# A change to a kernel

A Trainium2 kernel in raw Bass. Each change is traced through the code before it is run; then its result is given, and at the end why.

## The inputs

From the reference program:

~~~python
kernel_name = 'mk_flamingo_gated_d2_seqx_r4_f7f0a2'
~~~

The reference program's inputs, by name, type and shape:

~~~text
x: float32 [8, 256, 256]
ctx_1024: float32 [8, 120, 256]
mask_Bx1x1xS2_ff0: float32 [8, 1, 1, 120]
g_xattn: float32 [2]
g_ffn: float32 [2]
L0_xattn_Wq: float32 [256, 256]
L0_xattn_bq: float32 [256]
L0_xattn_Wk: float32 [256, 256]
L0_xattn_bk: float32 [256]
L0_xattn_Wv: float32 [256, 256]
L0_xattn_bv: float32 [256]
L0_xattn_Wo: float32 [256, 256]
L0_xattn_bo: float32 [256]
L0_ffn_router_w: float32 [256, 8]
L0_ffn_w_gate: float32 [8, 256, 688]
L0_ffn_w_up: float32 [8, 256, 688]
L0_ffn_w_down: float32 [8, 688, 256]
L1_xattn_Wq: float32 [256, 256]
L1_xattn_bq: float32 [256]
L1_xattn_Wk: float32 [256, 256]
L1_xattn_bk: float32 [256]
L1_xattn_Wv: float32 [256, 256]
L1_xattn_bv: float32 [256]
L1_xattn_Wo: float32 [256, 256]
L1_xattn_bo: float32 [256]
L1_ffn_router_w: float32 [8, 256]
L1_ffn_w1_all: float32 [8, 256, 256]
L1_ffn_w2_all: float32 [8, 256, 256]
~~~

## The kernel

This version passes the check below. Parts that the changes do not touch are left out, as marked.

~~~python
from contextlib import ExitStack
import concourse.bass as bass
from concourse import mybir
F32 = mybir.dt.float32
BF16 = mybir.dt.bfloat16
I32 = mybir.dt.int32
U32 = mybir.dt.uint32
ALU = mybir.AluOpType
ACT = mybir.ActivationFunctionType
X = mybir.AxisListType.X
P = 128
NEG = -1000000000.0
def need(eng, sem, value):
    if not isinstance(value, int) or value > 0:
        eng.wait_ge(sem, value)
def apart(eng, passed, *waits):
    for sem, v in waits:
        need(eng, sem, v)
    if any(not isinstance(v, int) for _, v in waits):
        eng.sem_inc(passed, 1)
def flamingo_kernel(nc, x, ctx_rows, mask, g_xattn, g_ffn, attn_w, attn_b, router_w, experts, out):
    NB, S, D = x.shape
    K = ctx_rows.shape[1]
    H = 16
    DH = D // H
    HP = P // DH
    KT = D // P
    NT = NB * S // P
    QT = S // P
    NE = router_w[0].shape[1]
    TOPK = 2
    CH = 4 * K
    HID = [experts[0][0].shape[2], experts[1][0].shape[2]]
    KD = [-(-h // P) for h in HID]
    MAX_BLOCKS = (NT * P * TOPK + NE * (P - 1)) // P
    REGION = NT * P + P
    UPW = [2 * HID[0], HID[1]]
    EW = [KT * UPW[l] + KD[l] * D for l in range(2)]
    U3 = 3
    assert MAX_BLOCKS % U3 == 0 and QT == 2 and KT == 2
    xs_dram = nc.dram_tensor("xs_dram", [NE * REGION, D], F32, kind="Internal").ap()
    ys_dram = nc.dram_tensor("ys_dram", [MAX_BLOCKS * P, D], F32, kind="Internal").ap()
    es = ExitStack()
    with es:
        def sb(name, shape, dt=F32):
            return es.enter_context(nc.sbuf_tensor(name, shape, dt))
        def sem(name):
            return es.enter_context(nc.semaphore(name))
# ... lines 49 to 55 left out
        bv = sb("bv", [P, 2, D])
        bo = sb("bo", [P, 2, D])
        gates = sb("gates", [P, 4])
        tg = sb("tg", [P, 4])
        mask3 = sb("mask3", [P, NB, K], BF16)
        ctx_sb = sb("ctx_sb", [P, D])
        ctxT = sb("ctxT", [P, KT, K])
        kT = sb("kT", [P, KT, K])
        v_tmp = sb("v_tmp", [P, D])
        v_pad = sb("v_pad", [P, H, 4 * DH])
        xn1 = sb("xn1", [P, QT, D])
        xn1T = sb("xn1T", [P, KT, S])
        qT = sb("qT", [P, KT, S])
        pT = sb("pT", [P, 2, 4 * P])
        rsums = sb("rsums", [P, KT, 2, P])
        cT = sb("cT", [P, KT, P])
        xn2 = sb("xn2", [P, QT, D])
        share = sb("share", [P, 3968])
        s_sb = share[:, 0:2 * HP * K].rearrange("p (h n) -> p h n", h=2)
        kbd = share[:, 2 * HP * K:4 * HP * K].rearrange("p (m h k) -> p m h k", m=2, h=HP)
        xg = share[:, 0:768].rearrange("p (u d) -> p u d", u=U3)
        xgT = share[:, 768:1024].rearrange("p (k n) -> p k n", k=KT)
        act_sb = share[:, 1024:1712]
        h_sb = share[:, 1712:2400]
# ... lines 80 to 82 left out
        p_buf = w_all[:, (NE - 1) * EW[0]:(NE - 1) * EW[0] + 2 * H * K].rearrange("p (q n) -> p q n", q=2)
# ... lines 84 to 117 left out
        be = sb("be", [P, MAX_BLOCKS])
# ... lines 119 to 126 left out
        ident = sb("ident", [P, P])
# ... lines 128 to 137 left out
        ps = es.enter_context(nc.psum_tensor("ps", [P, 8, 512], F32))
# ... lines 139 to 147 left out
        D_ga = sem("results_gathered")
        D_out = [sem(f"out_stored{i}") for i in range(2)]
        C_g = sem("consts_pool")
        C_v = sem("consts_vector")
        C_a = sem("gates_ready")
        p_k, p_xnT, p_q, p_v, p_ctx = (sem(n) for n in ("k_psum", "xn1T_psum", "q_psum", "v_psum", "ctxT_psum"))
        p_s, p_t, p_pv, p_o = (sem(n) for n in ("scores_psum", "probsT_psum", "ctx_chunk_psum", "o_psum"))
        p_x2, p_lg, p_rk = (sem(n) for n in ("xn2T_psum", "logits_psum", "rank_psum"))
        a_k, a_xnT, a_q, a_ctx = (sem(n) for n in ("k_sb_ready", "xn1T_ready", "q_ready", "ctxT_ready"))
        a_t, a_exp, a_x2, a_lg = (sem(n) for n in ("probsT_ready", "exp_ready", "xn2T_ready", "logits_ready"))
        d_v, d_max, d_sub, d_c = (sem(n) for n in ("v_ready", "max_ready", "shifted_ready", "cT_ready"))
        d_o, d_res, d_st2, d_mv2, d_xn2 = (sem(n) for n in ("o_read", "residual_ready", "stats2_ready", "meanvar2_ready", "xn2_ready"))
        d_st1, d_mv1, d_xn1 = (sem(n) for n in ("stats1_ready", "meanvar1_ready", "xn1_ready"))
        d_r1, d_mask, d_rk, d_slot, d_cum = (sem(n) for n in ("route_step", "mask_ready", "rank_read", "slots_ready", "cum_ready"))
        d_r2 = sem("route2_step")
        d_keep = sem("batch_kept")
        d_f = sem("final_route_step")
        d_rs = sem("inverse_sums_ready")
        d_m = sem("mask_split_step")
        d_tm = sem("top_max_ready")
        d_comb, d_c1, d_yn = (sem(n) for n in ("combined", "combine_step", "gather_index_ready"))
        g_kbd, g_ve2, g_rs2, g_ve1, g_rs1, g_vp = (sem(n) for n in (
            "kbd_ready", "vareps2", "rstd2_ready", "vareps1", "rstd1_ready", "vpad_ready"))
        f_cnt = sem("count_psum")
        f_exp = sem("top_exp_ready")
        b_x, b_up, b_h, b_hT, b_y = (sem(n) for n in ("blkT_psum", "up_psum", "h_used", "hT_psum", "y_psum"))
        e_x, e_act, e_hT, e_hTv, e_y, e_h = (sem(n) for n in ("blkT_ready", "act_ready", "hT_ready_a", "hT_ready_v", "y_ready", "h_ready"))
# ... lines 175 to 177 left out
        NSMALL = 2 * 5 + 3
        def run_steps(eng, l, step):
            step(-1, False, True, True, False)
            step(0, True, True, True, False)
            step(1, True, True, True, True)
            with eng.Fori(2, NB - 2) as b:
                step(b, True, True, True, True)
            step(NB - 2, True, True, False, True)
            step(NB - 1, True, False, False, True)
            step(NB, False, False, False, True)
        def run_blocks(eng, l, step):
            for j in range(U3 + 1):
                step(j, j % U3, (j - 1) // U3, j == 0, False)
            with eng.Fori(1, (MAX_BLOCKS - U3) // U3) as i:
                for u in range(U3):
                    step(U3 * i + (1 + u), (1 + u) % U3, i, False, False)
            for j in (MAX_BLOCKS - 2, MAX_BLOCKS - 1):
                step(j, j % U3, (j - 1) // U3, False, j == MAX_BLOCKS - 1)
        UP = [[(0, 0, 344), (1, HID[0], 344), (2, 344, 344), (3, HID[0] + 344, 344)], [(0, 0, HID[1])]]
        DOWN = [[(c, min(P, HID[l] - c * P)) for c in range(KD[l])] for l in range(2)]
        @block.sync
        def _(sp):
            xv = x.rearrange("b (t p) d -> p (b t) d", p=P)
            def load_ctx(l, b):
                sp.dma_start(ctx_sb[0:K, :], ctx_rows[b % NB if isinstance(b, int) else b, :, :]).then_inc(L_ctx, 16)
            def load_att(l):
                for i in (1, 0, 2, 3):
                    sp.dma_start(w_att[:, i, :, :], attn_w[l][i].rearrange("(k p) n -> p k n", p=P)).then_inc(L_w, 16)
            sp.dma_start(x_sb[:, 0:2, :], xv[:, 0:2, :]).then_inc(L_x[0], 16)
            sp.dma_start(ctx_sb[0:K, :], ctx_rows[0, :, :]).then_inc(L_ctx, 16)
            load_att(0)
            for l in range(2):
                q_b, k_b, v_b, o_b = attn_b[l]
                sp.dma_start(bq[:, l, :], q_b).then_inc(L_small, 16)
                sp.dma_start(bk[:, l, :], k_b).then_inc(L_small, 16)
                sp.dma_start(bv[:, l, :], v_b.unsqueeze(0).to_broadcast([P, D])).then_inc(L_small, 16)
                sp.dma_start(bo[:, l, :], o_b.unsqueeze(0).to_broadcast([P, D])).then_inc(L_small, 16)
                sp.dma_start(wr[:, l, :, :], router_w[l].rearrange("(k p) n -> p k n", p=P)).then_inc(L_small, 16)
            sp.dma_start(mask_bc, mask.unsqueeze(0).to_broadcast([P, NB, K])).then_inc(L_small, 16)
            sp.dma_start(gates[:, 0:2], g_xattn.unsqueeze(0).to_broadcast([P, 2])).then_inc(L_small, 16)
            sp.dma_start(gates[:, 2:4], g_ffn.unsqueeze(0).to_broadcast([P, 2])).then_inc(L_small, 16)
            for i, (a, z) in enumerate(((2, 4), (4, 8), (8, 16))):
                sp.dma_start(x_sb[:, a:z, :], xv[:, a:z, :]).then_inc(L_x[i + 1], 16)
            for l in range(2):
                with sp.Fori(1, NB) as b:
                    sp.wait_ge(p_ctx, NB * l + b)
                    sp.dma_start(ctx_sb[0:K, :], ctx_rows[bass.ds(b, 1), :, :].rearrange("b k d -> (b k) d")).then_inc(L_ctx, 16)
                sp.wait_ge(p_ctx, NB * (l + 1))
                if l == 0:
                    sp.dma_start(ctx_sb[0:K, :], ctx_rows[0, :, :]).then_inc(L_ctx, 16)
                    sp.wait_ge(p_o, NT)
                    load_att(1)
                sp.wait_ge(D_sc, 16 * TOPK * NT * (l + 1))
                sp.wait_ge(D_pad, 16 * NE * (l + 1))
                sp.wait_ge(d_f, 16 + 22 * l)
                def load_block(j, u):
                    J = MAX_BLOCKS * l + j
                    if not (isinstance(j, int) and j < U3):
                        sp.wait_ge(b_x, J - U3 + 1)
                    row = sp.value_load(xrow_i[0:1, bass.ds(j, 1)], min_val=0, max_val=NE * REGION - P)
                    sp.dma_start(xg[:, u, :], xs_dram[bass.ds(row, P), :]).then_inc(L_xg[u], 16)
                def store_block(j, u):
                    J = MAX_BLOCKS * l + j
                    sp.wait_ge(e_y, J + 1)
                    sp.dma_start(ys_dram[bass.ds(j * P, P), :], y_sb[:, u, :]).then_inc(D_y[u], 16)
                for j in range(U3):
                    load_block(j, j)
                with sp.Fori(1, MAX_BLOCKS // U3) as i:
                    for u in range(U3):
                        load_block(U3 * i + u, u)
                        store_block(U3 * i + (u - U3), u)
                for j in range(MAX_BLOCKS - U3, MAX_BLOCKS):
                    store_block(j, j % U3)
            ov = out.rearrange("b (t p) d -> p b t d", p=P)
            for b in range(NB):
                sp.wait_ge(d_comb, NT + 2 * (b + 1))
                sp.dma_start(ov[:, b, :, :], x_sb[:, 2 * b:2 * b + 2, :]).then_inc(D_out[b % 2], 16)
            sp.wait_ge(D_out[0], 16 * NB // 2)
            sp.wait_ge(D_out[1], 16 * NB // 2)
        @block.gpsimd
        def _(g):
            g.memset(ident[:], 0.0).then_inc(C_g, 1)
            g.memset(hmask[:], 1.0).then_inc(C_g, 1)
            g.memset(tri[:], 1.0).then_inc(C_g, 1)
            g.memset(ones[:], 1.0).then_inc(C_g, 1)
            g.memset(lower[:], 1.0).then_inc(C_g, 1)
            g.memset(mhalf[:], -0.5).then_inc(C_g, 1)
            g.wait_ge(C_g, 6)
            g.affine_select(out=ident[:], in_=ident[:], compare_op=ALU.not_equal, fill=1.0, base=0,
                            pattern=[[-1, P]], channel_multiplier=1).then_inc(C_g, 1)
            g.affine_select(out=hmask[:], in_=hmask[:], compare_op=ALU.is_ge, fill=0.0, base=0,
                            pattern=[[-DH, HP]], channel_multiplier=1).then_inc(C_g, 1)
            g.wait_ge(C_g, 8)
            g.affine_select(out=hmask[:], in_=hmask[:], compare_op=ALU.is_ge, fill=0.0, base=DH - 1,
                            pattern=[[DH, HP]], channel_multiplier=-1).then_inc(C_g, 1)
            g.affine_select(out=tri[:], in_=tri[:], compare_op=ALU.is_ge, fill=0.0, base=-1,
                            pattern=[[1, P]], channel_multiplier=-1).then_inc(C_g, 1)
            g.affine_select(out=lower[:], in_=lower[:], compare_op=ALU.is_ge, fill=0.0, base=-1,
                            pattern=[[1, NE], [-1, NE]], channel_multiplier=0).then_inc(C_g, 1)
            def ramp(t, n, step, base, per):
                return g.iota(t, pattern=[[step, n]], base=base, channel_multiplier=per,
                              allow_small_or_imprecise_dtypes=True)
            ramp(iota8[:], NE, 1, 0, 0)
            ramp(eR[:], NE, REGION, 0, 0)
            ramp(padbase[:], NE, REGION, 0, 1)
            ramp(thr[:], NT, P, 0, 0).then_inc(C_g, 1)
            ramp(jrow[:], MAX_BLOCKS, 1, 0, 0).then_inc(C_g, 1)
            g.memset(v_pad[:], 0.0).then_inc(C_g, 1)
            g.wait_ge(C_g, 14)
            for s in range(2):
                g.memset(v_pad[:, s::2, (2 + s) * DH:(3 + s) * DH], 1.0).then_inc(C_g, 1)
            def rstd(mv, ve, out_, ready, s_ve, v_ve, s_out):
                g.tensor_scalar(ve, mv, 1e-5, None, ALU.add).then_inc(s_ve, 1)
                g.wait_ge(s_ve, v_ve)
                g.tensor_tensor(out_, ve, ready, ALU.pow).then_inc(s_out, 1)
            for l in range(2):
                def ln1_rstd(B):
                    apart(g, g_passed, (d_mv1, 2 * B + 2))
                    rstd(mv1[:, :, 1], ve1[:], rstd1[:], mhalf[:], g_ve1, B + 1, g_rs1)
                def gather(B):
                    apart(g, g_passed, (d_yn, B + 1))
                    for t in range(2):
                        for k in range(TOPK):
                            g.indirect_dma_start(yg[:, 0, t, k, :], None, ys_dram,
                                                 bass.IndirectOffsetOnAxis(ap=ynow[:, t, k:k + 1], axis=0)
                                                 ).then_inc(D_ga, 16)
                def ln2_rstd(U, qt):
                    apart(g, g_passed, (d_mv2, U + 1))
                    rstd(mv2[:, qt, 1:2], ve2[:, qt:qt + 1], rstd2[:, qt:qt + 1], mhalf[:, 0:1], g_ve2, U + 1, g_rs2)
# ... lines 307 to 311 left out
                def step(b, cur, nxt, nn, prev):
                    B = NB * l + b
                    if nxt:
                        g.wait_ge(a_k, B + 2)
                        if cur:
                            g.wait_ge(p_s, 4 * B + 4)
                        g.tensor_tensor(kbd, kT[:, :, :].unsqueeze(2).to_broadcast([P, KT, HP, K]),
                                        hmask[:, :].unsqueeze(1).unsqueeze(3).to_broadcast([P, KT, HP, K]),
                                        ALU.mult).then_inc(g_kbd, 1)
                    if cur:
                        ln2_rstd(2 * B, 0)
                    if nn and l == 1:
                        gather(b + 2)
                    if prev:
                        apart(g, g_passed, (d_slot, B))
                        for t in range(2):
                            for k in range(TOPK):
                                g.indirect_dma_start(xs_dram, bass.IndirectOffsetOnAxis(ap=slot_now[:, t, k:k + 1], axis=0),
                                                     xn1[:, t, :], None).then_inc(D_sc, 16)
                    if cur:
                        ln2_rstd(2 * B + 1, 1)
                    if nxt:
                        apart(g, g_passed, (d_v, B + 2), (p_pv, 8 * B + 8 if cur else 0))
                        for s in range(2):
                            i = g.tensor_copy(v_pad[0:K, s::2, s * DH:(s + 1) * DH],
                                              v_tmp[0:K, :].rearrange("p (g s d) -> p s g d", s=2, d=DH)[:, s, :, :])
                        i.then_inc(g_vp, 1)
                    if nn:
                        ln1_rstd(B + 2)
# ... lines 341 to 357 left out
        def _(a):
# ... lines 359 to 379 left out
            for l in range(2):
                def ctx_evac(B):
                    a.wait_ge(p_ctx, B + 1)
                    if not (isinstance(B, int) and B == 0):
                        a.wait_ge(p_v, B)
                    a.copy(ctxT[:, :, :], ps[:, 7, 0:KT * K].rearrange("p (k n) -> p k n", k=KT)).then_inc(a_ctx, 1)
                def t_evac(U, c):
                    a.wait_ge(p_t, 4 * U + c + 1)
                    need(a, p_pv, 4 * U + c - 1)
                    a.copy(pT[0:K, c % 2, :], ps[0:K, 4 + c % 2, :]).then_inc(a_t, 1)
                def exp(U, qt, h):
                    a.wait_ge(d_sub, 2 * U + h + 1)
                    need(a, p_t, 4 * U - 4)
                    a.activation(p_buf[:, qt, h * HP * K:(h + 1) * HP * K], s_sb[:, h, :], ACT.Exp).then_inc(a_exp, 1)
                def x2_evac(U):
                    a.wait_ge(p_x2, U + 1)
                    need(a, p_lg, U)
                    a.copy(xn2T[:, :, :], ps[:, 7, 0:KT * P].rearrange("p (k n) -> p k n", k=KT)).then_inc(a_x2, 1)
                def lg_evac(U, B, qt):
                    a.wait_ge(p_lg, U + 1)
                    need(a, d_mask, B)
                    a.copy(logits[:, qt, :], ps[:, 7, 0:NE]).then_inc(a_lg, 1)
                ctx_evac(NB * l)
                def step(b, cur, nxt, nn, prev):
                    B = NB * l + b
                    U = 2 * B
                    if cur:
                        t_evac(U, 0)
                        t_evac(U, 1)
                    if nxt:
                        a.wait_ge(p_k, B + 2)
                        need(a, g_kbd, B + 1)
                        for m in range(KT):
                            i = a.activation(kT[:, m, :], ps[:, 7, m * K:(m + 1) * K], ACT.Identity, bias=bk[:, l, m:m + 1])
                        i.then_inc(a_k, 1)
                    if cur:
                        t_evac(U, 2)
                    if nxt:
                        a.wait_ge(p_xnT, B + 2)
                        need(a, p_q, B + 1)
                        a.copy(xn1T[:, :, :], ps[:, 7, :].rearrange("p (k n) -> p k n", k=KT)).then_inc(a_xnT, 1)
                    if cur:
                        t_evac(U, 3)
                    if nxt:
                        a.wait_ge(p_q, B + 2)
                        need(a, p_s, 4 * B + 4)
                        for m in range(KT):
                            i = a.activation(qT[:, m, :], ps[:, 7, m * S:(m + 1) * S], ACT.Identity,
                                             bias=bq4[:, l, m:m + 1], scale=0.25)
                        i.then_inc(a_q, 1)
                    if cur:
                        exp(U + 1, 1, 1)
                    if prev:
                        x2_evac(U - 1)
                        lg_evac(U - 1, B - 1, 1)
                    if nxt:
                        exp(U + 2, 0, 0)
                    if cur:
                        t_evac(U + 1, 0)
                        t_evac(U + 1, 1)
                    if nxt:
                        exp(U + 2, 0, 1)
                    if cur:
                        t_evac(U + 1, 2)
                        x2_evac(U)
                        t_evac(U + 1, 3)
                        lg_evac(U, B, 0)
                    if nxt:
                        exp(U + 3, 1, 0)
                    if nn:
                        ctx_evac(B + 2)
                run_steps(a, l, step)
                if l == 0:
                    a.wait_ge(p_t, 4 * NT)
                    a.wait_ge(p_lg, NT)
                    load_experts(0, [NE - 1])
                a.wait_ge(d_f, 17 + 22 * l)
                a.activation(top8[:, :, :], top8[:, :, :], ACT.Exp).then_inc(f_exp, 1)
                def blk(j, u, i, first, last):
                    J = MAX_BLOCKS * l + j
# ... lines 460 to 471 left out
                    n = min(4, KD[l])
                    a.copy(hT[:, 0:n, :], ps[:, 4, 0:n * P].rearrange("p (c n) -> p c n", c=n)).then_inc(e_hT, 1)
                run_blocks(a, l, blk)
                if l == 0:
# ... lines 476 to 478 left out
        def _(v):
            v.memset(cumb[:], 0.0).then_inc(C_v, 1)
            v.wait_ge(L_small, 16 * NSMALL)
            v.tensor_scalar(mask_bc, mask_bc, NEG, None, ALU.mult).then_inc(C_v, 1)
            v.memset(mask3[:], 0.0).then_inc(C_v, 1)
            v.wait_ge(C_a, 2)
            for l in range(2):
                v.tensor_scalar(bo[:, l, :], bo[:, l, :], tg[:, l:l + 1], None, ALU.mult).then_inc(C_v, 1)
            v.wait_ge(C_v, 5)
            for part in range(3):
# ... lines 489 to 492 left out
                v.wait_ge(d_m, 3 * part + 3)
            v.wait_ge(C_g, 14)
            for l in range(2):
                F = 22 * l
                def ln1_stats(B, b, loaded=None):
                    if loaded is not None:
                        v.wait_ge(loaded, 16)
                    for t in range(2):
                        v.bn_stats(st1[:, t, :], x_sb[:, 2 * b + t, :] if isinstance(b, int) else
                                   x_sb[:, bass.ds(2 * b + t, 1), :]).then_inc(d_st1, 1)
                    for t in range(2):
                        apart(v, d_passed, (d_st1, 2 * B + t + 1))
                        v.bn_aggr(mv1[:, t, :], st1[:, t, :]).then_inc(d_mv1, 1)
                def ln1_apply(B, b):
                    v.wait_ge(g_rs1, B + 1)
                    v.wait_ge(d_mv1, 2 * B + 2)
                    need(v, p_xnT, B)
                    need(v, D_sc, 64 * (B - 2))
                    for t in range(2):
                        i = v.tensor_scalar(xn1[:, t:t + 1, :], x_sb[:, bass.ds(2 * b + t, 1), :], mv1[:, t, 0:1],
                                            rstd1[:, t:t + 1], ALU.subtract, ALU.mult)
                    i.then_inc(d_xn1, 1)
                def combine(B, b):
                    v.wait_ge(D_ga, 64 * (B + 1))
                    for k in range(TOPK):
                        for t in range(2):
                            if k:
                                v.wait_ge(d_c1, 2 * B + t + 1)
                            xt = x_sb[:, bass.ds(2 * b + t, 1), :]
                            v.scalar_tensor_tensor(
                                out=xt, in0=yg[:, 0, t, k:k + 1, :], scalar=wcomb[:, bass.ds(2 * b + t, 1), k:k + 1].rearrange("p a b -> p (a b)"),
                                in1=xt, op0=ALU.mult, op1=ALU.add).then_inc(d_comb if k else d_c1, 1)
                def next_index(B, b):
                    apart(v, d_passed, (D_ga, 64 * B))
                    v.tensor_copy(ynow[:, :, :], yslot[:, bass.ds(2 * b, 2), :]).then_inc(d_yn, 1)
                def shift(U, h):
                    v.wait_ge(p_s, 2 * U + h + 1)
                    sps = ps[:, 2 * h:2 * h + 2, 0:CH].rearrange("p c (h k) -> p c h k", h=4)
                    s4 = s_sb[:, h, :].rearrange("p (c h k) -> p c h k", c=2, h=4)
                    m4 = mx[:, h, :].rearrange("p (c h) -> p c h", c=2)
                    need(v, a_exp, 2 * U + h - 1)
                    v.tensor_reduce(m4, sps, X, ALU.max).then_inc(d_max, 1)
                    v.wait_ge(d_max, 2 * U + h + 1)
                    v.tensor_tensor(s4, sps, m4.unsqueeze(3).to_broadcast([P, 2, 4, K]),
                                    ALU.subtract).then_inc(d_sub, 1)
                def divide(U):
                    v.wait_ge(p_pv, 4 * U + 4)
                    need(v, d_c, U)
                    both = ps[:, 6, :].rearrange("p (k g q) -> p k g q", k=KT, g=2)
                    for r0 in (0, 64):
                        v.reciprocal(rsums[r0:r0 + 32, :, :, :], both[r0 + 32:r0 + 64, :, :, :]).then_inc(d_rs, 1)
                    need(v, p_o, U)
                    v.wait_ge(d_rs, 2 * U + 2)
                    for g4 in range(4):
                        r0 = 64 * (g4 % 2)
                        i = v.tensor_tensor(cT[32 * g4:32 * g4 + 32, :, :], both[r0:r0 + 32, :, g4 // 2, :],
                                            rsums[r0:r0 + 32, :, g4 // 2, :], ALU.mult)
                    i.then_inc(d_c, 1)
                def residual(U, T, qt):
                    v.wait_ge(p_o, U + 1)
                    xt = x_sb[:, bass.ds(T, 1), :]
                    v.scalar_tensor_tensor(out=xt, in0=ps[:, 7, 0:D].unsqueeze(1), scalar=tg[:, l:l + 1], in1=xt,
                                           op0=ALU.mult, op1=ALU.add).then_inc(d_o, 1)
                    v.wait_ge(d_o, U + 1)
                    v.tensor_tensor(xt, xt, bo[:, l, :].unsqueeze(1), ALU.add).then_inc(d_res, 1)
                    apart(v, d_passed, (d_res, U + 1))
                    v.bn_stats(st2[:, qt, :], xt).then_inc(d_st2, 1)
                    apart(v, d_passed, (d_st2, U + 1))
                    v.bn_aggr(mv2[:, qt, :], st2[:, qt, :]).then_inc(d_mv2, 1)
                def keep(B, nxt):
                    if nxt:
                        v.wait_ge(p_xnT, B + 3)
                    need(v, D_sc, 64 * B)
                    v.wait_ge(d_xn2, 2 * B + 2)
                    v.tensor_copy(xn1[:, :, :], xn2[:, :, :]).then_inc(d_keep, 1)
                def ln2_apply(U, T, B, qt):
                    v.wait_ge(g_rs2, U + 1)
                    v.wait_ge(d_mv2, U + 1)
                    if qt == 0:
                        need(v, d_keep, B)
                    v.tensor_scalar(xn2[:, qt:qt + 1, :], x_sb[:, bass.ds(T, 1), :], mv2[:, qt, 0:1], rstd2[:, qt:qt + 1],
                                    ALU.subtract, ALU.mult).then_inc(d_xn2, 1)
                def route1(B, b):
                    apart(v, d_passed, (a_lg, 2 * B + 2))
# ... lines 577 to 586 left out
                    v.tensor_tensor(oh, iota8[:, :].unsqueeze(1).unsqueeze(1).to_broadcast([P, 2, TOPK, NE]),
                                    idxf[:, :, :].unsqueeze(3).to_broadcast([P, 2, TOPK, NE]), ALU.is_equal).then_inc(d_r1, 1)
                    v.wait_ge(d_r1, 7 * B + 7)
                    need(v, p_rk, B)
                    need(v, d_cum, 2 * B)
                    v.tensor_tensor(maskb[:, :, :], oh[:, :, 0, :], oh[:, :, 1, :], ALU.add).then_inc(d_mask, 1)
                def route2(B, b):
                    v.wait_ge(p_rk, B + 1)
                    v.tensor_tensor(rk[:, :, :], ps[:, 7, 0:2 * NE].rearrange("p (t e) -> p t e", t=2),
                                    eR[:, :].unsqueeze(1).to_broadcast([P, 2, NE]), ALU.add).then_inc(d_rk, 1)
                    v.wait_ge(d_rk, B + 1)
                    v.tensor_tensor(prod[:, :, :, :], onehot[:, bass.ds(2 * b, 2), :, :],
                                    rk[:, :, :].unsqueeze(2).to_broadcast([P, 2, TOPK, NE]), ALU.mult).then_inc(d_r2, 1)
                    v.tensor_tensor(cumb[:, :], cumb[:, :], maskb[:, 0, :], ALU.add).then_inc(d_cum, 1)
                    v.wait_ge(d_r2, 2 * B + 1)
                    v.tensor_reduce(slotf[:, bass.ds(2 * b, 2), :], prod[:, :, :, :], X, ALU.add).then_inc(d_r2, 1)
                    v.wait_ge(d_cum, 2 * B + 1)
                    v.tensor_tensor(cumb[:, :], cumb[:, :], maskb[:, 1, :], ALU.add).then_inc(d_cum, 1)
                    apart(v, d_passed, (d_r2, 2 * B + 2), (D_sc, 64 * B))
                    v.tensor_copy(slot_now[:, :, :], slotf[:, bass.ds(2 * b, 2), :]).then_inc(d_slot, 1)
                def value_bias(B):
                    v.wait_ge(p_v, B + 1)
                    need(v, g_vp, B)
                    v.tensor_tensor(v_tmp[0:K, :], ps[0:K, 7, 0:D], bv[0:K, l, :], ALU.add).then_inc(d_v, 1)
                if l == 1:
                    next_index(0, 0)
                    combine(0, 0)
                    v.wait_ge(d_comb, 2)
                ln1_stats(NB * l, 0, L_x[0] if l == 0 else None)
                ln1_apply(NB * l, 0)
                def step(b, cur, nxt, nn, prev):
                    B = NB * l + b
                    U = 2 * B
                    if nxt:
                        value_bias(B + 1)
                    if cur:
                        divide(U)
                    if nxt:
                        shift(U + 2, 0)
                    if prev:
                        route1(B - 1, b - 1)
                    if cur:
                        residual(U, 2 * b, 0)
                    if nxt:
                        shift(U + 2, 1)
                    if prev:
                        keep(B - 1, nxt)
                    if cur:
                        ln2_apply(U, 2 * b, B, 0)
                    if prev:
                        route2(B - 1, b - 1)
                    if nn and l == 1:
                        next_index(b + 2, b + 2)
                    if cur:
                        divide(U + 1)
                    if nxt:
                        shift(U + 3, 0)
                    if cur:
                        residual(U + 1, 2 * b + 1, 1)
                    if nxt:
                        shift(U + 3, 1)
                    if cur:
                        ln2_apply(U + 1, 2 * b + 1, B, 1)
                    if nn:
                        if l == 1:
                            combine(b + 2, b + 2)
                            apart(v, d_passed, (d_comb, 2 * (b + 2) + 2))
                        if l == 0 and not cur:
                            v.wait_ge(L_x[1], 16)
                        if l == 0 and cur and not prev:
                            v.wait_ge(L_x[2], 16)
                            v.wait_ge(L_x[3], 16)
                        ln1_stats(B + 2, b + 2)
                        ln1_apply(B + 2, b + 2)
# ... lines 661 to 666 left out
                v.wait_ge(d_f, F + 1)
                v.tensor_tensor(pad_i[:, :], cnt[:, :], padbase[:, :], ALU.add).then_inc(d_f, 1)
                c16 = cmpb[:, 0:NE * NT].rearrange("p (e t) -> p e t", e=NE)
                v.tensor_tensor(c16, cnt[:, :].unsqueeze(2).to_broadcast([P, NE, NT]),
                                thr[:, :].unsqueeze(1).to_broadcast([P, NE, NT]), ALU.is_gt).then_inc(d_f, 1)
                v.wait_ge(d_f, F + 3)
                v.tensor_reduce(nb[:, :], c16, X, ALU.add).then_inc(d_f, 1)
                v.wait_ge(d_f, F + 4)
                c8 = cmpb[:, 0:NE * NE].rearrange("p (e f) -> p e f", e=NE)
                v.tensor_tensor(c8, lower[:, :, :], bc(nb[:, :], NE), ALU.mult).then_inc(d_f, 1)
                v.wait_ge(d_f, F + 5)
                v.tensor_reduce(sbk[:, :], c8, X, ALU.add).then_inc(d_f, 1)
                v.wait_ge(d_f, F + 6)
                v.tensor_scalar(tot1[:, :], nb[:, NE - 1:NE], sbk[:, NE - 1:NE], -1.0, ALU.add, ALU.add).then_inc(d_f, 1)
                v.wait_ge(d_f, F + 7)
                v.tensor_scalar(jc[:, :], jrow[:, :], tot1[:, 0:1], None, ALU.min).then_inc(d_f, 1)
# ... lines 683 to 686 left out
                v.wait_ge(d_f, F + 9)
                v.tensor_reduce(be[:, :], cj, X, ALU.add).then_inc(d_f, 1)
                v.wait_ge(d_f, F + 10)
                v.tensor_tensor(cj, cj, bc(sbk[:, :], MAX_BLOCKS), ALU.mult).then_inc(d_f, 1)
                v.wait_ge(d_f, F + 11)
                v.tensor_reduce(sbx[:, :], cj, X, ALU.max).then_inc(d_f, 1)
                v.wait_ge(d_f, F + 12)
                v.tensor_tensor(jc[:, :], jc[:, :], sbx[:, :], ALU.subtract).then_inc(d_f, 1)
                v.wait_ge(d_f, F + 13)
                v.tensor_scalar(jc[:, :], jc[:, :], float(P), -float(REGION), ALU.mult, ALU.add).then_inc(d_f, 1)
                v.wait_ge(d_f, F + 14)
                v.scalar_tensor_tensor(out=xrow_i[:, :], in0=be[:, :], scalar=float(REGION), in1=jc[:, :],
                                       op0=ALU.mult, op1=ALU.add).then_inc(d_f, 1)
                v.tensor_scalar(woff_i[:, :], be[:, :], float(EW[l]), -float(EW[l]), ALU.mult, ALU.add).then_inc(d_f, 1)
                v.wait_ge(d_tm, l + 1)
                v.tensor_tensor(top8[:, :, :], top8[:, :, :], zsum[:, :].unsqueeze(2).to_broadcast([P, NT, 8]),
                                ALU.subtract).then_inc(d_f, 1)
                v.scalar_tensor_tensor(out=yoff[:, :], in0=sbk[:, :], scalar=float(P), in1=eR[:, :],
                                       op0=ALU.mult, op1=ALU.subtract).then_inc(d_f, 1)
                v.wait_ge(d_f, F + 18)
                c32 = cmpb[:, 0:NT * TOPK * NE].rearrange("p (n e) -> p n e", e=NE)
                v.tensor_tensor(c32, onehot[:, :, :, :].rearrange("p t k e -> p (t k) e"), bc(yoff[:, :], NT * TOPK),
                                ALU.mult).then_inc(d_f, 1)
                v.wait_ge(d_f, F + 19)
                v.tensor_reduce(yslot[:, :, :].rearrange("p t k -> p (t k)"), c32, X, ALU.add).then_inc(d_f, 1)
                v.wait_ge(d_f, F + 20)
                v.tensor_tensor(yslot[:, :, :], yslot[:, :, :], slotf[:, :, :], ALU.add).then_inc(d_f, 1)
                v.memset(cumb[:], 0.0).then_inc(d_f, 1)
                def blk(j, u, i, first, last):
                    J = MAX_BLOCKS * l + j
                    if first:
                        x_evac(J, j)
                    if l == 0:
                        for q in range(2):
# ... lines 721 to 723 left out
                            v.tensor_tensor(h_sb[:, 344 * q:344 * q + 344], act_sb[:, 344 * q:344 * q + 344],
                                            ps[:, 2 * q + 1, 0:344], ALU.mult).then_inc(e_h, 1)
                    else:
                        v.wait_ge(e_act, 2 * MAX_BLOCKS + j + 1)
                        v.wait_ge(b_hT, 2 * MAX_BLOCKS + j)
                        v.tensor_tensor(h_sb[:, 0:HID[1]], act_sb[:, 0:HID[1]], act_sb[:, 0:HID[1]], ALU.mult).then_inc(e_h, 1)
                    if not last:
                        x_evac(J + 1, j + 1)
# ... lines 732 to 741 left out
                def x_evac(J, j):
                    v.wait_ge(b_x, J + 1)
                    need(v, b_up, 4 * j if l == 0 else 4 * MAX_BLOCKS + j)
                    v.tensor_copy(xgT[:, :, :], ps[:, 7, 0:KT * P].rearrange("p (k n) -> p k n", k=KT)).then_inc(e_x, 1)
                def y_evac(J, u, i):
                    v.wait_ge(b_y, J + 1)
                    need(v, D_y[u], 16 * i + 16 * (MAX_BLOCKS // U3) * l)
                    v.tensor_copy(y_sb[:, u, :], ps[:, 6, 0:D]).then_inc(e_y, 1)
                v.wait_ge(f_exp, l + 1)
                e01 = top8[:, :, 0:TOPK]
                v.tensor_reduce(zsum[:, :], top8[:, :, :], X, ALU.add).then_inc(C_v, 1)
                v.tensor_tensor(wcomb[:, :, 0], top8[:, :, 0], top8[:, :, 1], ALU.add).then_inc(C_v, 1)
                v.wait_ge(C_v, 5 + 6 * l + 2)
                v.scalar_tensor_tensor(out=zsum[:, :], in0=zsum[:, :], scalar=1e-6 if l == 0 else 0.0, in1=wcomb[:, :, 0],
                                       op0=ALU.mult, op1=ALU.add).then_inc(C_v, 1)
                v.wait_ge(C_v, 5 + 6 * l + 3)
                v.reciprocal(zsum[:, :], zsum[:, :]).then_inc(C_v, 1)
                v.wait_ge(C_v, 5 + 6 * l + 4)
                v.tensor_scalar(zsum[:, :], zsum[:, :], tg[:, 2 + l:3 + l], None, ALU.mult).then_inc(C_v, 1)
                v.wait_ge(C_v, 5 + 6 * l + 5)
                v.tensor_tensor(wcomb[:, :, :], e01, zsum[:, :].unsqueeze(2).to_broadcast([P, NT, TOPK]), ALU.mult).then_inc(C_v, 1)
                v.wait_ge(C_v, 5 + 6 * l + 6)
                run_blocks(v, l, blk)
            with v.Fori(0, NB) as b:
                apart(v, d_passed, (D_ga, 64 * b + 64 * NB))
                v.tensor_copy(ynow[:, :, :], yslot[:, bass.ds(2 * b, 2), :]).then_inc(d_yn, 1)
                combine(b + NB, b)
        @block.tensor
        def _(t):
            t.wait_ge(C_g, 16)
            for l in range(2):
                def ctx_t(B):
                    t.wait_ge(L_ctx, 16 * (B + 1))
                    for k in range(KT):
                        i = t.transpose(ps[:, 7, k * K:(k + 1) * K], ctx_sb[0:K, k * P:(k + 1) * P], ident[0:K, 0:K])
                    i.then_inc(p_ctx, 1)
                def k_proj(B):
                    t.wait_ge(a_ctx, B + 1)
                    for m in range(KT):
                        for k in range(KT):
                            i = t.matmul(ps[:, 7, m * K:(m + 1) * K], w_att[:, 1, k, m * P:(m + 1) * P], ctxT[:, k, :],
                                         start=(k == 0), stop=(k == KT - 1))
                    i.then_inc(p_k, 1)
                def x_t(B):
                    t.wait_ge(d_xn1, B + 1)
                    t.wait_ge(a_k, B + 1)
                    for k in range(KT):
                        for q in range(QT):
                            i = t.transpose(ps[:, 7, k * S + q * P:k * S + (q + 1) * P], xn1[:, q, k * P:(k + 1) * P], ident[:, :])
                    i.then_inc(p_xnT, 1)
                def q_proj(B):
                    t.wait_ge(a_xnT, B + 1)
                    for m in range(KT):
                        for k in range(KT):
                            i = t.matmul(ps[:, 7, m * S:(m + 1) * S], w_att[:, 0, k, m * P:(m + 1) * P], xn1T[:, k, :],
                                         start=(k == 0), stop=(k == KT - 1))
                    i.then_inc(p_q, 1)
                def v_proj(B):
                    t.wait_ge(a_q, B + 1)
                    for k in range(KT):
                        i = t.matmul(ps[0:K, 7, 0:D], ctxT[:, k, :], w_att[:, 2, k, :], start=(k == 0), stop=(k == KT - 1))
                    i.then_inc(p_v, 1)
                def score(b, U, qt, c):
                    h = c // 2
                    if c % 2 == 0:
                        need(t, d_sub, 2 * U + h - 1)
                    if l == 0:
                        t.matmul(ps[:, c, 0:CH].rearrange("p (h k) -> p h k", h=4), ones[0:96, :],
                                 mask3[0:96, bass.ds(b, 1), :].to_broadcast([96, 4, K]), start=True, stop=False)
                    i = t.matmul(ps[:, c, 0:CH], qT[:, h, qt * P:(qt + 1) * P],
                                 kbd[:, h, 4 * (c % 2):4 * (c % 2) + 4, :], start=(l == 1), stop=True)
                    if c % 2 == 1:
                        i.then_inc(p_s, 1)
                def probs_t(U, qt, c):
                    if c % 2 == 0:
                        t.wait_ge(a_exp, 2 * U + c // 2 + 1)
                    need(t, a_t, 4 * U + c - 1)
                    for h in range(4):
                        i = t.transpose(ps[0:K, 4 + c % 2, h * P:(h + 1) * P],
                                        p_buf[:, qt, (4 * c + h) * K:(4 * c + h + 1) * K], ident[:, :])
                    i.then_inc(p_t, 1)
                def values(U, B, c):
                    t.wait_ge(a_t, 4 * U + c + 1)
                    if c == 0:
                        t.wait_ge(g_vp, B + 1)
                        need(t, d_c, U)
                    for h4 in range(4):
                        h = 4 * c + h4
                        g4 = (h % HP) // 2
                        col = 2 * (h // HP) + g4 // 2
                        i = t.matmul(ps[64 * (g4 % 2):64 * (g4 % 2) + 64, 6, col * P:(col + 1) * P], v_pad[0:K, h, :],
                                     pT[0:K, c % 2, h4 * P:(h4 + 1) * P], start=(h % 2 == 0), stop=(h % 2 == 1))
                    i.then_inc(p_pv, 1)
                def out_proj(U):
                    t.wait_ge(d_c, U + 1)
                    for k in range(KT):
                        i = t.matmul(ps[:, 7, 0:D], cT[:, k, :], w_att[:, 3, k, :], start=(k == 0), stop=(k == KT - 1))
                    i.then_inc(p_o, 1)
                def x2_t(U, qt):
                    t.wait_ge(d_xn2, U + 1)
                    for k in range(KT):
                        i = t.transpose(ps[:, 7, k * P:(k + 1) * P], xn2[:, qt, k * P:(k + 1) * P], ident[:, :])
                    i.then_inc(p_x2, 1)
                def route(U):
                    t.wait_ge(a_x2, U + 1)
                    for k in range(KT):
                        i = t.matmul(ps[:, 7, 0:NE], xn2T[:, k, :], wr[:, l, k, :], start=(k == 0), stop=(k == KT - 1))
                    i.then_inc(p_lg, 1)
                def ranks(B):
                    t.wait_ge(d_mask, B + 1)
                    need(t, d_cum, 2 * B)
                    t.matmul(ps[:, 7, 0:NE], tri[:, :], maskb[:, 0, :], start=True, stop=False)
                    t.matmul(ps[:, 7, 0:NE], ones[:, :], cumb[:, :], start=False, stop=True)
                    t.matmul(ps[:, 7, NE:2 * NE], tri[:, :], maskb[:, 1, :], start=True, stop=False)
                    t.matmul(ps[:, 7, NE:2 * NE], ones[:, :], maskb[:, 0, :], start=False, stop=False)
                    t.matmul(ps[:, 7, NE:2 * NE], ones[:, :], cumb[:, :], start=False, stop=True).then_inc(p_rk, 1)
# ... lines 858 to 863 left out
                def step(b, cur, nxt, nn, prev):
                    B = NB * l + b
                    U = 2 * B
# ... lines 867 to 874 left out
                    if nxt:
                        x_t(B + 1)
                    if cur:
                        values(U, B, 1)
                        probs_t(U, 0, 3)
                    if nxt:
                        q_proj(B + 1)
                    if cur:
                        values(U, B, 2)
                    if nxt:
                        v_proj(B + 1)
                    if cur:
                        values(U, B, 3)
                    if nxt:
                        t.wait_ge(g_kbd, B + 2)
                        t.wait_ge(a_q, B + 2)
                        score(b + 1, U + 2, 0, 0)
                    if prev:
                        if nxt:
                            t.wait_ge(d_v, B + 2)
                        x2_t(U - 1, 1)
                    if nxt:
                        score(b + 1, U + 2, 0, 1)
# ... lines 898 to 901 left out
                    if cur:
                        if prev:
                            t.wait_ge(a_lg, U)
                        else:
                            t.wait_ge(d_v, B + 2)
# ... lines 907 to 912 left out
                    if prev:
                        if cur:
                            t.wait_ge(d_o, U + 1)
                        else:
                            t.wait_ge(a_lg, U)
                        ranks(B - 1)
                    if cur:
                        values(U + 1, B, 0)
                        probs_t(U + 1, 1, 2)
                        if prev:
                            t.wait_ge(d_rk, B)
                        x2_t(U, 0)
                        values(U + 1, B, 1)
                        probs_t(U + 1, 1, 3)
                        values(U + 1, B, 2)
                        route(U)
                        values(U + 1, B, 3)
                    if nxt:
                        score(b + 1, U + 3, 1, 0)
                        score(b + 1, U + 3, 1, 1)
                        score(b + 1, U + 3, 1, 2)
                    if cur:
                        t.wait_ge(a_lg, U + 1)
                        out_proj(U + 1)
                    if nxt:
                        score(b + 1, U + 3, 1, 3)
                    if nn:
# ... lines 940 to 950 left out
                def block_t(j, u, i):
                    J = MAX_BLOCKS * l + j
                    t.wait_ge(L_xg[u], 16 * i + (16 + 16 * (MAX_BLOCKS // U3) * l))
                    need(t, e_x, J)
                    for k in range(KT):
                        i = t.transpose(ps[:, 7, k * P:(k + 1) * P], xg[:, u, k * P:(k + 1) * P], ident[:, :])
                    i.then_inc(b_x, 1)
                def up(j):
                    J = MAX_BLOCKS * l + j
# ... lines 960 to 983 left out
                def down(j):
                    J = MAX_BLOCKS * l + j
# ... lines 986 to 1005 left out
def kernel(**inputs):
# ... lines 1007 to 1011 left out
    def dram(name, a):
        a = np.ascontiguousarray(a)
        arrays[name] = a
        return nc.dram_tensor(name, a.shape, mybir.dt.from_np(a.dtype), kind="ExternalInput").ap()
    I = {k: np.asarray(v) for k, v in inputs.items()}
# ... lines 1017 to 1028 left out
    out = nc.dram_tensor("out", x.shape, F32, kind="ExternalOutput").ap()
# ... lines 1030 to 1034 left out
~~~

## The check

Each version is built for the chip and then run in the instruction-level simulator with its race detector on. The run must end, and the outputs must be finite and agree with the reference within bounds. A version can fail by a data race, a semaphore race, a deadlock, NaN or inf, wrong values, a read of memory that it has not written, or a refusal by the build. The simulator fills memory that was never written with NaN and refuses most reads of bytes that still belong to an earlier tile.

## Change 1, to the kernel above

~~~diff
--- before.py
+++ after.py
@@ -62,12 +62,14 @@
         ctxT = sb("ctxT", [P, KT, K])
         kT = sb("kT", [P, KT, K])
         v_tmp = sb("v_tmp", [P, D])
-        v_pad = sb("v_pad", [P, H, 4 * DH])
+        v_pad = sb("v_pad", [P, H, 2 * DH])
         xn1 = sb("xn1", [P, QT, D])
         xn1T = sb("xn1T", [P, KT, S])
         qT = sb("qT", [P, KT, S])
         pT = sb("pT", [P, 2, 4 * P])
-        rsums = sb("rsums", [P, KT, 2, P])
+        rT = sb("rT", [P, KT, P])
+        rsum = sb("rsum", [P, QT, H])
+        rinv = sb("rinv", [P, QT, H])
         cT = sb("cT", [P, KT, P])
         xn2 = sb("xn2", [P, QT, D])
         share = sb("share", [P, 3968])
@@ -154,7 +156,7 @@
         p_s, p_t, p_pv, p_o = (sem(n) for n in ("scores_psum", "probsT_psum", "ctx_chunk_psum", "o_psum"))
         p_x2, p_lg, p_rk = (sem(n) for n in ("xn2T_psum", "logits_psum", "rank_psum"))
         a_k, a_xnT, a_q, a_ctx = (sem(n) for n in ("k_sb_ready", "xn1T_ready", "q_ready", "ctxT_ready"))
-        a_t, a_exp, a_x2, a_lg = (sem(n) for n in ("probsT_ready", "exp_ready", "xn2T_ready", "logits_ready"))
+        a_t, a_exp, a_rt, a_x2, a_lg = (sem(n) for n in ("probsT_ready", "exp_ready", "rinvT_ready", "xn2T_ready", "logits_ready"))
         d_v, d_max, d_sub, d_c = (sem(n) for n in ("v_ready", "max_ready", "shifted_ready", "cT_ready"))
         d_o, d_res, d_st2, d_mv2, d_xn2 = (sem(n) for n in ("o_read", "residual_ready", "stats2_ready", "meanvar2_ready", "xn2_ready"))
         d_st1, d_mv1, d_xn1 = (sem(n) for n in ("stats1_ready", "meanvar1_ready", "xn1_ready"))
@@ -162,7 +164,7 @@
         d_r2 = sem("route2_step")
         d_keep = sem("batch_kept")
         d_f = sem("final_route_step")
-        d_rs = sem("inverse_sums_ready")
+        d_sum, d_ri, p_rt = sem("sums_ready"), sem("rinv_ready"), sem("rinvT_psum")
         d_m = sem("mask_split_step")
         d_tm = sem("top_max_ready")
         d_comb, d_c1, d_yn = (sem(n) for n in ("combined", "combine_step", "gather_index_ready"))
@@ -283,9 +285,6 @@
             ramp(thr[:], NT, P, 0, 0).then_inc(C_g, 1)
             ramp(jrow[:], MAX_BLOCKS, 1, 0, 0).then_inc(C_g, 1)
             g.memset(v_pad[:], 0.0).then_inc(C_g, 1)
-            g.wait_ge(C_g, 14)
-            for s in range(2):
-                g.memset(v_pad[:, s::2, (2 + s) * DH:(3 + s) * DH], 1.0).then_inc(C_g, 1)
             def rstd(mv, ve, out_, ready, s_ve, v_ve, s_out):
                 g.tensor_scalar(ve, mv, 1e-5, None, ALU.add).then_inc(s_ve, 1)
                 g.wait_ge(s_ve, v_ve)
@@ -399,6 +398,10 @@
                     a.wait_ge(p_lg, U + 1)
                     need(a, d_mask, B)
                     a.copy(logits[:, qt, :], ps[:, 7, 0:NE]).then_inc(a_lg, 1)
+                def rt_evac(U):
+                    a.wait_ge(p_rt, U + 1)
+                    need(a, d_c, U)
+                    a.copy(rT[:, :, :], ps[:, 6, KT * P:2 * KT * P].rearrange("p (k q) -> p k q", k=KT)).then_inc(a_rt, 1)
                 ctx_evac(NB * l)
                 def step(b, cur, nxt, nn, prev):
                     B = NB * l + b
@@ -429,6 +432,7 @@
                         i.then_inc(a_q, 1)
                     if cur:
                         exp(U + 1, 1, 1)
+                        rt_evac(U)
                     if prev:
                         x2_evac(U - 1)
                         lg_evac(U - 1, B - 1, 1)
@@ -444,6 +448,7 @@
                         x2_evac(U)
                         t_evac(U + 1, 3)
                         lg_evac(U, B, 0)
+                        rt_evac(U + 1)
                     if nxt:
                         exp(U + 3, 1, 0)
                     if nn:
@@ -535,19 +540,20 @@
                     v.wait_ge(d_max, 2 * U + h + 1)
                     v.tensor_tensor(s4, sps, m4.unsqueeze(3).to_broadcast([P, 2, 4, K]),
                                     ALU.subtract).then_inc(d_sub, 1)
+                def totals(U, qt, h):
+                    v.wait_ge(a_exp, 2 * U + h + 1)
+                    hs = slice(h * HP, (h + 1) * HP)
+                    v.tensor_reduce(rsum[:, qt, hs], p_buf[:, qt, h * HP * K:(h + 1) * HP * K]
+                                    .rearrange("p (h k) -> p h k", h=HP), X, ALU.add).then_inc(d_sum, 1)
+                    v.wait_ge(d_sum, 2 * U + h + 1)
+                    need(v, p_rt, U - 1)
+                    v.reciprocal(rinv[:, qt, hs], rsum[:, qt, hs]).then_inc(d_ri, 1)
                 def divide(U):
                     v.wait_ge(p_pv, 4 * U + 4)
-                    need(v, d_c, U)
-                    both = ps[:, 6, :].rearrange("p (k g q) -> p k g q", k=KT, g=2)
-                    for r0 in (0, 64):
-                        v.reciprocal(rsums[r0:r0 + 32, :, :, :], both[r0 + 32:r0 + 64, :, :, :]).then_inc(d_rs, 1)
+                    v.wait_ge(a_rt, U + 1)
                     need(v, p_o, U)
-                    v.wait_ge(d_rs, 2 * U + 2)
-                    for g4 in range(4):
-                        r0 = 64 * (g4 % 2)
-                        i = v.tensor_tensor(cT[32 * g4:32 * g4 + 32, :, :], both[r0:r0 + 32, :, g4 // 2, :],
-                                            rsums[r0:r0 + 32, :, g4 // 2, :], ALU.mult)
-                    i.then_inc(d_c, 1)
+                    v.tensor_tensor(cT[:, :, :], ps[:, 6, 0:KT * P].rearrange("p (k q) -> p k q", k=KT), rT[:, :, :],
+                                    ALU.mult).then_inc(d_c, 1)
                 def residual(U, T, qt):
                     v.wait_ge(p_o, U + 1)
                     xt = x_sb[:, bass.ds(T, 1), :]
@@ -620,6 +626,7 @@
                     if nxt:
                         value_bias(B + 1)
                     if cur:
+                        totals(U + 1, 1, 1)
                         divide(U)
                     if nxt:
                         shift(U + 2, 0)
@@ -637,6 +644,9 @@
                         route2(B - 1, b - 1)
                     if nn and l == 1:
                         next_index(b + 2, b + 2)
+                    if nxt:
+                        totals(U + 2, 0, 0)
+                        totals(U + 2, 0, 1)
                     if cur:
                         divide(U + 1)
                     if nxt:
@@ -647,6 +657,8 @@
                         shift(U + 3, 1)
                     if cur:
                         ln2_apply(U + 1, 2 * b + 1, B, 1)
+                    if nxt:
+                        totals(U + 3, 1, 0)
                     if nn:
                         if l == 1:
                             combine(b + 2, b + 2)
@@ -768,7 +780,7 @@
                 combine(b + NB, b)
         @block.tensor
         def _(t):
-            t.wait_ge(C_g, 16)
+            t.wait_ge(C_g, 14)
             for l in range(2):
                 def ctx_t(B):
                     t.wait_ge(L_ctx, 16 * (B + 1))
@@ -828,10 +840,16 @@
                     for h4 in range(4):
                         h = 4 * c + h4
                         g4 = (h % HP) // 2
-                        col = 2 * (h // HP) + g4 // 2
-                        i = t.matmul(ps[64 * (g4 % 2):64 * (g4 % 2) + 64, 6, col * P:(col + 1) * P], v_pad[0:K, h, :],
+                        i = t.matmul(ps[32 * g4:32 * g4 + 32, 6, (h // HP) * P:(h // HP + 1) * P], v_pad[0:K, h, :],
                                      pT[0:K, c % 2, h4 * P:(h4 + 1) * P], start=(h % 2 == 0), stop=(h % 2 == 1))
                     i.then_inc(p_pv, 1)
+                def rinv_t(U, qt):
+                    t.wait_ge(d_ri, 2 * U + 2)
+                    need(t, a_rt, U)
+                    for k in range(KT):
+                        i = t.transpose(ps[:, 6, (KT + k) * P:(KT + k + 1) * P],
+                                        rinv[:, qt, k * HP:(k + 1) * HP].unsqueeze(2).to_broadcast([P, HP, DH]), ident[:, :])
+                    i.then_inc(p_rt, 1)
                 def out_proj(U):
                     t.wait_ge(d_c, U + 1)
                     for k in range(KT):
@@ -881,6 +899,7 @@
                         q_proj(B + 1)
                     if cur:
                         values(U, B, 2)
+                        rinv_t(U, 0)
                     if nxt:
                         v_proj(B + 1)
                     if cur:
@@ -925,6 +944,7 @@
                         values(U + 1, B, 1)
                         probs_t(U + 1, 1, 3)
                         values(U + 1, B, 2)
+                        rinv_t(U + 1, 1)
                         route(U)
                         values(U + 1, B, 3)
                     if nxt:
~~~

### Trace

1. The hunks, in order.
   - `v_pad` narrows from 4*DH to 2*DH. `rsums` is replaced by `rT` [P,2,128], `rsum` and `rinv` [P,2,16].
   - `a_rt`, `d_sum`, `d_ri` and `p_rt` are new; `d_rs` goes.
   - Pool loses its `wait_ge(C_g, 14)` and the two memsets of 1.0.
   - ScalarE gains `rt_evac`, which reads bank 6 columns 256..511 and is called twice a step.
   - VectorE gains `totals` (four calls a step). `divide` reads bank 6 columns 0..255 and `rT`.
   - TensorE waits for C_g 14 instead of 16. `values` writes 32 partitions at `32 * g4`. `rinv_t` writes bank 6 columns 256..511 after `values(..., 2)`.

2. C_g: six memsets give 6, two selects 8, three more 11, `thr` 12, `jrow` 13, the `v_pad` memset 14. Thus 14 is the new total, and no printed wait asks for 16. Does Pool's first copy into `v_pad` still follow the memset? The copy waits `d_v`, which comes from `value_bias`, which waits `p_v`, from a TensorE that first passed `t.wait_ge(C_g, 14)`. That chain orders it.

3. Layout. The copy puts even heads at columns 0..15 and odd heads at 16..31, with zeros elsewhere. `values` for c=3 has h=12..15, g4=2,2,3,3, at partitions 64..95 and 96..127, columns 128..255. Each pair starts at even h and accumulates at odd h, consecutively. Row 32*g4+16*s+d equals 16*(h%8)+d. `rinv_t` produces row 16*h+d from `rinv[q, h]`, so factor and value match.

4. Does the transpose break an accumulation group? It runs between `values(U, B, 2)` and `values(U, B, 3)`. Each pair is finished inside one call, so clearing the bank's bits costs nothing. Finished data stays, since only bits are cleared.

5. Operands. `divide` has one PSUM input and one SBUF input, both at partition 0, output fp32 SBUF. The transpose's input is SBUF with a zero-step inner dimension; dim 0 still steps partitions. The Trainium skill does not say that a zero step is illegal for a stationary operand, nor that it is legal; the kernel shows zero-step broadcast only on a moving operand (`mask3`). Some doubt remains about a shape check of the builder.

6. Counts for `totals`. Step -1 runs (0,0,0), (0,0,1), (1,1,0); step 0 starts with (1,1,1). So `d_sum` and `d_ri` reach 1, 2, 3, 4 in index order. `rinv_t(0, 0)` waits 2 and `rinv_t(1, 1)` waits 4. Middle step b=5 of layer 0, U=10: the opening total gives 24, `rinv_t(10, 0)` waits 22 and `rinv_t(11, 1)` waits 24. In step NB - 1 `nxt` is false; only the opening total runs, and it completes unit U+1.

7. Reuse of buffers. `rinv[:, qt]` of unit U-2 is released by `need(v, p_rt, U - 1)`. `rT` is released by `need(a, d_c, U)`. Could an `exp` overwrite `p_buf` while a total still reads it? exp(U+2,0,0) waits `d_sub` of shift(U+2,0), which VectorE reaches after totals of U have passed their own `d_sum` wait. For exp(U+3,1,1), shift(U+3,1) follows totals(U+1,1,1). Ordered. The layer-end expert load waits `p_lg` NT, downstream of the last divide.

8. Could the queues lock? VectorE opens with `value_bias(B+1)`, needing `v_proj(B+1)` behind `rinv_t(U, 0)`; the latter needs totals made a step earlier. Then totals(U+1,1,1) needs exp(U+1,1,1), behind ScalarE's q evacuation, whose p_q comes before that point on TensorE. `rt_evac(U)` needs `d_c` U, from the previous step. Later totals(U+2,0,1) waits for exp(U+2,0,1), behind t_evac(U+1,1), which needs p_pv 4U+4, from values(U,3). `divide(U + 1)` waits for rt_evac(U+1), behind lg_evac(U), behind x2_t(U), which follows ln2_apply(U), issued earlier. No cycle in the printed lines; part of TensorE's `step` is left out.

9. Who else touches bank 6 while `rt_evac` reads it? TensorE in step b, U=2b:
   - `values(U, B, 2)`, `rinv_t(U, 0)` (increments `p_rt`), `v_proj`, which waits `a_q`, then `values(U, B, 3)`, which waits only `a_t` 4U+4.
   ScalarE:
   - `t_evac(U, 3)` (makes a_t 4U+4), q evacuation (makes `a_q`), exp(U+1,1,1), `rt_evac(U)`.
   Both waits TensorE passes are met before `rt_evac(U)` is issued. For U=0: `p_rt`=1, then TensorE needs a_t 4 and `a_q` 2, both already made, and writes bank 6 columns 128..255, partitions 64..127. ScalarE, after its exp, needs `p_rt` 1 and reads bank 6, all partitions, columns 256..511.

10. Does some other line separate them? `rt_evac` waits `p_rt` and `d_c`, never `p_pv` 4U+4. `values(..., 3)` never waits `a_rt`. t_evac(U+1,1), which needs p_pv 4U+4, comes after the read on ScalarE. The `need(t, a_rt, U)` in the next `rinv_t` comes too late. So neither access precedes the other.

11. The second call is alike. After `rinv_t(U+1, 1)` TensorE does `route(U)`, then `values(U + 1, B, 3)`, waiting a_t 4U+8, made by t_evac(U+1,3). ScalarE meanwhile does lg_evac(U), then `rt_evac(U + 1)`. `t.wait_ge(a_lg, U + 1)` follows the values call. Again unordered, in every step.

12. The bytes are disjoint, but the Trainium skill on PSUM states that a TensorE write and a ScalarE read in one bank and 32-partition quadrant collide even at disjoint columns, and that guarding must go by bank and quadrant. Quadrants 2 and 3 are shared here. Before the change, bank 6 in the attention part was read only by `divide`, after p_pv 4U+4 and before the next `values`.

13. Weighing. Arithmetic, counts, reuse and queue order hold in the printed lines. The fault met first is the unordered pair `rt_evac(0)` and `values(0, 0, 3)` in bank 6, repeated for each unit. The remaining doubt is whether the detector judges by bank or by bytes; by bytes alone the version would probably pass. The forecast is a PSUM bank conflict.

Verdict before the run: it fails with a data race (chance of passing: 39 in 100).

### Result

The version was refused by the build.

~~~text
AssertionError: matmul: the stationary operand (lhsT) lowers to [[32, 128], [1, 8], [0, 16]], which must be a [K, M] pattern with exactly one free dimension (got 3 dims including the partition dim); slice or rearrange lhsT so its free dims merge (the compiler back end: "RHS AP can only have one free dimension")
  line 965, in _: run_steps(t, l, step)
  line 183, in run_steps: step(0, True, True, True, False)
  line 902, in step: rinv_t(U, 0)
  line 850, in rinv_t: i = t.transpose(ps[:, 6, (KT + k) * P:(KT + k + 1) * P],
~~~

## Trying a fix

The message refuses the stationary operand of `t.transpose` in `rinv_t(U, 0)`: `[[32, 128], [1, 8], [0, 16]]` has two free dimensions. A row of `rinv` is QT * H = 32 elements, the slice takes HP = 8 heads, and `to_broadcast` repeats each DH = 16 times with step 0. Steps 1 and 0 cannot merge. Step 5 doubted this, without settling it. The repair can supply 128 contiguous columns per `k`. Writing the repetition in `totals` does so without a second copy: VectorE operands already take such broadcasts. No other printed stationary operand has this form. Steps 9 to 12 also hold: `rt_evac` and `values(..., 3)` are unordered in bank 6. A wait on `a_rt` before the fourth chunk orders them.

~~~diff
--- before.py
+++ after.py
@@ -70,5 +70,5 @@
         rT = sb("rT", [P, KT, P])
         rsum = sb("rsum", [P, QT, H])
-        rinv = sb("rinv", [P, QT, H])
+        rinv = sb("rinv", [P, QT, D])
         cT = sb("cT", [P, KT, P])
         xn2 = sb("xn2", [P, QT, D])
@@ -548,5 +548,6 @@
                     v.wait_ge(d_sum, 2 * U + h + 1)
                     need(v, p_rt, U - 1)
-                    v.reciprocal(rinv[:, qt, hs], rsum[:, qt, hs]).then_inc(d_ri, 1)
+                    v.reciprocal(rinv[:, qt, h * P:(h + 1) * P].rearrange("p (h d) -> p h d", h=HP),
+                                 rsum[:, qt, hs].unsqueeze(2).to_broadcast([P, HP, DH])).then_inc(d_ri, 1)
                 def divide(U):
                     v.wait_ge(p_pv, 4 * U + 4)
@@ -838,4 +839,6 @@
                         t.wait_ge(g_vp, B + 1)
                         need(t, d_c, U)
+                    if c == 3:
+                        t.wait_ge(a_rt, U + 1)
                     for h4 in range(4):
                         h = 4 * c + h4
@@ -849,5 +852,5 @@
                     for k in range(KT):
                         i = t.transpose(ps[:, 6, (KT + k) * P:(KT + k + 1) * P],
-                                        rinv[:, qt, k * HP:(k + 1) * HP].unsqueeze(2).to_broadcast([P, HP, DH]), ident[:, :])
+                                        rinv[:, qt, k * P:(k + 1) * P], ident[:, :])
                     i.then_inc(p_rt, 1)
                 def out_proj(U):
~~~

The stationary operand becomes one free dimension of 128 with step 1. The new buffers `rT`, `rsum` and `rinv` take 800 floats per partition, against 1024 freed by `v_pad` and `rsums`. The new wait asks for `a_rt` U+1, whose producer needs only TensorE work placed before the fourth chunk, including `route(U)` for the second unit. Left-out lines of `step` and a refusal of the broadcast by `reciprocal` remain the risks; a pass is likely. Chance of passing: 84 in 100.

The patched version passed the check.

The run confirms that the 128-column slice of `rinv` passes the build and that the whole version gives accepted values without a deadlock; the patched version was not run on a chip. The patch cures the refused operand. The `a_rt` wait was never tested alone, so its need is unproven by the runs. Placing `rinv_t` after `values(..., 3)` would also order them.

## Why change 1 failed

For a matmul or transpose without `perf_mode`, as here, the builder requires the stationary operand to lower to a [K, M] pattern with one free dimension, and a transpose's input is that operand. The rule comes from the message. Two free dimensions like these, of 8 and 16 elements, merge only when the outer step equals the inner step times its count, which a step of 0 inside a step of 1 never gives. Before the change TensorE made the sums through the columns of 1.0 in `v_pad`, and VectorE inverted them from PSUM into `rsums` and multiplied by it; the inverses were never a stationary operand.

On a chip. The build refuses this version, so no program exists and nothing reaches a chip.

The trace in hindsight. Step 5 went wrong. It noted that the zero-step operand was stationary and that the kernel broadcasts only a moving operand (`mask3`) on TensorE, then left "Some doubt remains about a shape check". It looked at the zero step but did not write out the free dimensions or try to merge them. Step 13 then ranked this doubt below the race and named the detector as the remaining one. A build refusal comes before any simulated race, so this doubt had to be settled first. The race was not the fault met first, and a detector that judges by bytes alone could not have let this version pass.

Steps 9 to 12 hold for a second fault, which the refusal kept from being run: `rt_evac` unordered with `values(..., 3)` in bank 6. The patched version orders the pair by the `a_rt` wait. No run had the contiguous operand with that pair unordered, so whether the detector would have reported the pair stays open.

To carry over. When a change feeds a view with several free dimensions, a broadcast among them, to a transpose or matmul as the stationary operand, write out its steps and counts and check that the free dimensions merge into one. To name the fault met first, settle a doubt about a build check before weighing a race that needs a run.
